# A change to a kernel

A Trainium2 kernel in raw Bass. Each change is traced through the code before it is run; then its result is given, and at the end why.

## The inputs

The reference program's inputs, by name, type and shape:

~~~text
L0_attn_hidden_states: float32 [1, 1024, 512]
L0_attn_qkv_w: float32 [12288, 512]
L0_attn_out_w: float32 [512, 4096]
L0_attn_gate_w: float32 [4096, 512]
L0_attn_norm_w: float32 [4096]
L0_ffn_w1: float32 [1376, 512]
L0_ffn_w3: float32 [1376, 512]
L0_ffn_w2: float32 [512, 1376]
L0_ffn_lora_A1: float32 [16, 512]
L0_ffn_lora_B1: float32 [1376, 16]
L0_ffn_lora_A3: float32 [16, 512]
L0_ffn_lora_B3: float32 [1376, 16]
L0_ffn_lora_A2: float32 [16, 1376]
L0_ffn_lora_B2: float32 [512, 16]
L1_attn_w_qkv: float32 [1536, 512]
L1_attn_q_ln_w: float32 [512]
L1_attn_q_ln_b: float32 [512]
L1_attn_k_ln_w: float32 [512]
L1_attn_k_ln_b: float32 [512]
L1_attn_w_out: float32 [512, 512]
L1_ffn_inter_w: float32 [512, 2048]
L1_ffn_inter_b: float32 [2048]
L1_ffn_output_w: float32 [2048, 512]
L1_ffn_output_b: float32 [512]
~~~

## The kernel

This version passes the check below. Parts that the changes do not touch are left out, as marked.

~~~python
import concourse.bass as bass
from concourse import mybir
from contextlib import ExitStack
F32 = mybir.dt.float32
F32R = mybir.dt.float32r
BF16 = mybir.dt.bfloat16
ALU = mybir.AluOpType
ACT = mybir.ActivationFunctionType
AX = mybir.AxisListType
P = 128
T = 1024
NT = T // P
D = 512
KT = D // P
BANK = 512
EPS = 1e-5
H0, DH0 = 32, 128
G4 = 4
NG = H0 // G4
NC = T // P
CST = 2 * P + 2
# ... lines 22 to 30 left out
def split_hi(engine, hi, src):
    return engine.tensor_scalar(hi, src, 1.0, 0.0, ALU.mult, ALU.add)
def take_wait(nc, top, step):
    if not isinstance(step, int):
        nc.gpsimd.tensor_tensor(top["tick"][:, :], top["neg_half"][:, 0:1], top["neg_half"][:, 1:2], ALU.mult)
class Sems:
# ... lines 37 to 40 left out
        if name not in self._known:
            self._known[name] = self._nc.alloc_semaphore(name=f"{self._stage}_{name}")
        return self._known[name]
    def _clear(self):
# ... lines 45 to 88 stand in the diff
    return nc.tensor.matmul(out, w_lo, x_hi, start=False, stop=stop)
def stage_attention0(nc, top, x_dram, wqkgv, wout, cst_dram, normw_dram):
    ctx = ExitStack()
    with ctx:
        def sb(name, shape, dt=F32):
            return ctx.enter_context(nc.sbuf_tensor(f"a0_{name}", shape, dt))
        s = Sems(nc, ctx, "a0")
        ps = ctx.enter_context(nc.psum_tensor("a0_ps", [P, 8, BANK], F32))
        flat = ps[:, :, :].rearrange("p b c -> p (b c)")
# ... lines 98 to 100 left out
        xh_h, xh_l = sb("xh_h", [P, KT, T], F32R), sb("xh_l", [P, KT, T], F32R)
        raw = sb("raw", [P, W4 + 512])
        w_h, w_l = sb("w_h", [P, G4, W4], F32R), sb("w_l", [P, G4, W4], F32R)
        o_h, o_l = sb("o_h", [P, 2, 512], F32R), sb("o_l", [P, 2, 512], F32R)
        cst = sb("cst", [P, 2, CST])
        nw = sb("nw", [P, H0])
        nw_half = sb("nw_half", [P, H0])
        v_nat = sb("v_nat", [P, NT, G4 * DH0])
# ... lines 109 to 114 left out
        g_h, g_l = sb("g_h", [P, 2, T], F32R), sb("g_l", [P, 2, T], F32R)
        sq, sq_sum = sb("sq", [P, T]), sb("sq_sum", [P, T])
        ms = sb("ms", [P, NT])
        rms = sb("rms", [P, NT])
# ... lines 119 to 124 stand in the diff
        block = ctx.enter_context(nc.Block())
        PROJ = [0, 7, 10, 13]
        Q_UNIT, K_UNIT, G_UNIT = [0, 1, 0, 1], [1, 0, 1, 0], [0, 1, 0, 1]
        @block.sync
        def _(sp):
            for t in range(NT):
# ... lines 131 to 146 stand in the diff
                load_out(g, j)
                if more or j < 2:
                    sp.wait_ge(s("state_done"), g * G4 + j + 1)
                    sp.dma_start(cst[:, j % 2, :], cst_dram[g + (j + 2) // G4, (j + 2) % G4]
                                 ).then_inc(s(f"cst_in{j % 2}"), 16)
            for j in range(G4):
                step(0, j, True)
            with sp.Fori(1, NG - 1) as g:
                for j in range(G4):
                    step(g, j, True)
            for j in range(G4):
                step(NG - 1, j, False)
            sp.wait_ge(s("attn_done"), H0)
            sp.dma_start(x_again[:, :, :], x_dram.rearrange("(t p) d -> p t d", p=P)).then_inc(s("x_again_in"), 16)
        @block.gpsimd
# ... lines 162 to 174 stand in the diff
                m = g * G4 + j
                pool.wait_ge(s("rawo_in"), 16 * m + 16)
                take_wait(nc, top, g)
                split_hi(nc.gpsimd, o_h[:, j % 2, :], raw[:, W4:W4 + 512]).then_inc(s("o_hi"), 1)
# ... lines 179 to 186 stand in the diff
                    split_weights(g + 1, j)
                pool.wait_ge(s("out_done"), 8 * g + (4 if j >= 2 else 0))
                split_out(g, j)
            for j in range(G4):
                step(0, j, True)
            with pool.Fori(1, NG - 1) as g:
                for j in range(G4):
                    step(g, j, True)
            for j in range(G4):
                step(NG - 1, j, False)
            pool.wait_ge(s("ms_ready"), 1)
            nc.gpsimd.tensor_tensor(rms[:, :], ms[:, :], top["neg_half"][:, 0:NT], ALU.pow
                                    ).then_inc(s("rms_ready"), 1)
        @block.scalar
        def _(act):
            ln_scalar(nc, act, s, b)
# ... lines 203 to 206 left out
            def step(g, j, first):
                n = g * G4 + j
                done = 16 * g + PROJ[j]
                act.wait_ge(s("proj_done"), done + 1)
                if not first:
                    act.wait_ge(s("scores_done"), n)
                    act.wait_ge(s("q_decayed"), n)
                nc.scalar.activation(qT[:, :], UNIT[Q_UNIT[j]], ACT.Silu).then_inc(s("q_ready"), 1)
                act.wait_ge(s("proj_done"), done + 2)
                nc.scalar.activation(kT[:, :], UNIT[K_UNIT[j]], ACT.Silu).then_inc(s("k_ready"), 1)
                if not first:
                    square(n)
                if j == 0:
                    for i in range(4):
                        act.wait_ge(s("proj_done"), done + 3 + i)
                        nc.scalar.activation(v_nat[:, 2 * i:2 * i + 2, :].rearrange("p a b -> p (a b)"),
                                             UNIT[i % 2], ACT.Silu).then_inc(s("v_ready"), 1)
                act.wait_ge(s("proj_done"), done + (7 if j == 0 else 3))
                if not first:
                    act.wait_ge(s("gated"), n)
                nc.scalar.activation(th[:, :], UNIT[G_UNIT[j]], ACT.Tanh, scale=0.5).then_inc(s("gate_ready"), 1)
            for j in range(G4):
                step(0, j, j == 0)
            with act.Fori(1, NG) as g:
                for j in range(G4):
                    step(g, j, False)
            square(H0)
        @block.vector
# ... lines 235 to 243 stand in the diff
            def states(n, jp):
                dve.wait_ge(s("updates_done"), n)
                nc.vector.tensor_copy(state[:, 0, :], TU[:, 0:P]).then_inc(s("state_step"), 1)
                for c in range(1, NC - 1):
                    dve.wait_ge(s("state_step"), (NC - 2) * (n - 1) + c)
                    nc.vector.scalar_tensor_tensor(
                        out=state[:, c, :], in0=state[:, c - 1, :], scalar=cst[:, jp % 2, CST - 1:CST],
                        in1=TU[:, c * P:(c + 1) * P], op0=ALU.mult, op1=ALU.add
                    ).then_inc(s("state_step" if c < NC - 2 else "state_done"), 1)
            def gate(n, jp, pairs):
                nwcol = nw_half[:, n - 1:n] if isinstance(n, int) else nw_half[:, bass.ds(n - 1, 1)]
                dve.wait_ge(s("gate_ready"), n)
                dve.wait_ge(s("squared"), n)
                nc.vector.scalar_tensor_tensor(out=gt[:, :], in0=th[:, :], scalar=1.0, in1=SC,
                                               op0=ALU.add, op1=ALU.mult).then_inc(s("gated"), 1)
                dve.wait_ge(s("sq_added"), n - 1)
                nc.vector.tensor_tensor(sq_sum[:, :], sq_sum[:, :], sq[:, :], ALU.add).then_inc(s("sq_added"), 1)
# ... lines 261 to 263 left out
                nc.vector.tensor_scalar(g_h[:, jp % 2, :], gt[:, :], nwcol, None, ALU.mult).then_inc(s("g_hi"), 1)
                dve.wait_ge(s("g_hi"), n)
                nc.vector.scalar_tensor_tensor(out=g_l[:, jp % 2, :], in0=gt[:, :], scalar=nwcol,
                                               in1=g_h[:, jp % 2, :], op0=ALU.mult, op1=ALU.subtract
                                               ).then_inc(s("g_ready"), 1)
            def add_out(pair):
                dve.wait_ge(s("out_added"), 4 * pair)
                for i in range(4):
                    dve.wait_ge(s("out_done"), 4 * pair + i + 1)
                    a = acc[:, 2 * i:2 * i + 2, :].rearrange("p a b -> p (a b)")
                    nc.vector.tensor_tensor(a, a, UNIT[(i + 1) % 2], ALU.add).then_inc(s("out_added"), 1)
            def step(g, j, first):
                n = g * G4 + j
                jp = (j - 1) % G4
                if not first:
# ... lines 279 to 281 left out
                dve.wait_ge(s(f"cst_in{j % 2}"), 32 * g + 16 * (j // 2) + 16)
                nc.vector.tensor_tensor(heads_of(qdT[:, :]), heads_of(qT[:, :]),
                                        cst[:, j % 2:j % 2 + 1, P:2 * P].to_broadcast([P, NC, P]), ALU.mult
                                        ).then_inc(s("q_decayed"), 1)
                if j == 2 or (j == 0 and not first):
                    add_out(2 * g - (j == 0))
                dve.wait_ge(s("keys_turned"), n + 1)
                nc.vector.tensor_scalar(k_nat[:, :, :].rearrange("p c d -> p (c d)"), TU,
                                        cst[:, j % 2, 2 * P:2 * P + 1], None, ALU.mult
                                        ).then_inc(s("k_nat_ready"), 1)
                dve.wait_ge(s("scores_done"), n + 1)
                nc.vector.tensor_tensor(sd[:, :, :], heads_of(SC),
                                        cst[:, j % 2:j % 2 + 1, 0:P].to_broadcast([P, NC, P]), ALU.mult
                                        ).then_inc(s("sd_ready"), 1)
            for j in range(G4):
                step(0, j, j == 0)
            with dve.Fori(1, NG) as g:
                for j in range(G4):
                    step(g, j, False)
            states(H0, G4 - 1)
            gate(H0, G4 - 1, None)
            add_out(2 * NG - 1)
            dve.wait_ge(s("sq_summed"), 1)
            nc.vector.tensor_scalar(ms[:, :], SC[:, 0:NT], 1.0 / (H0 * DH0), EPS, ALU.mult, ALU.add
# ... lines 306 to 309 left out
            for t in range(NT):
                nc.vector.scalar_tensor_tensor(out=x[:, t, :], in0=acc[:, t, :], scalar=rms[:, t:t + 1],
                                               in1=x_again[:, t, :], op0=ALU.mult, op1=ALU.add).then_inc(s("x_out"), 1)
            dve.wait_ge(s("x_out"), NT)
# ... lines 314 to 323 stand in the diff
                        last = mm3(nc, UNIT[unit][:, q], w_h[:, j, w], w_l[:, j, w], xh_h[:, k, q], xh_l[:, k, q],
                                   k == 0, k == KT - 1)
                last.then_inc(s("proj_done"), 1)
            def project_v(i):
                for a in range(2):
                    t = slice((2 * i + a) * P, (2 * i + a + 1) * P)
                    out = UNIT[i % 2][:, a * BANK:(a + 1) * BANK]
                    for k in range(KT):
                        last = mm3(nc, out, xh_h[:, k, t], xh_l[:, k, t], w_h[:, k, 3 * 512:], w_l[:, k, 3 * 512:],
                                   k == 0, k == KT - 1)
                last.then_inc(s("proj_done"), 1)
            def output(i):
                for a in range(2):
                    t = slice((2 * i + a) * P, (2 * i + a + 1) * P)
                    out = UNIT[(i + 1) % 2][:, a * BANK:(a + 1) * BANK]
# ... lines 339 to 353 left out
            def update(n, jp):
                pe.wait_ge(s("k_nat_ready"), n)
                for c in range(NC - 1):
                    last = nc.tensor.matmul(TU[:, c * P:(c + 1) * P], k_nat[:, c, :],
                                            v_nat[:, c, jp * DH0:(jp + 1) * DH0], start=True, stop=True)
                last.then_inc(s("updates_done"), 1)
            def attend(n, jp):
# ... lines 361 to 363 left out
                for c in range(NC):
                    q = slice(c * P, (c + 1) * P)
                    last = nc.tensor.matmul(SC[:, q], v_nat[:, c, jp * DH0:(jp + 1) * DH0], sd[:, c, :],
# ... lines 367 to 370 left out
            def score(n, first):
                pe.wait_ge(s("k_ready"), n + 1)
                if not first:
                    pe.wait_ge(s("state_done"), n)
                for c in range(NC):
                    q = slice(c * P, (c + 1) * P)
                    last = nc.tensor.transpose(TU[:, q], kT[:, q], ident[:, :])
                last.then_inc(s("keys_turned"), 1)
                if not first:
                    pe.wait_ge(s("gated"), n)
                for c in range(NC):
                    q = slice(c * P, (c + 1) * P)
                    last = nc.tensor.matmul(SC[:, q], kT[:, q], qT[:, q], start=True, stop=True)
                last.then_inc(s("scores_done"), 1)
# ... lines 385 to 391 stand in the diff
                    elif j == 1 and group0:
# ... lines 393 to 399 stand in the diff
                        pe.wait_ge(s("gate_ready"), n)
                    else:
                        pe.wait_ge(s("out_added"), 8 * g + (0 if j == 1 else 4))
                project(K_UNIT[j], j, 512)
                if not first:
                    attend(n, jp)
                if j == 0:
                    pe.wait_ge(s("w_ready"), n + G4)
# ... lines 408 to 418 left out
                project(G_UNIT[j], j, 1024)
                if j == 0 and not first:
# ... lines 421 to 423 left out
                score(n, first)
            for j in range(G4):
                step(0, j, j == 0, True)
            with pe.Fori(1, NG) as g:
                for j in range(G4):
                    step(g, j, False, False)
            update(H0, G4 - 1)
            attend(H0, G4 - 1)
# ... lines 432 to 438 left out
def stage_ffn0(nc, top, w1_dram, w3_dram, w2_dram, lora_a_dram, lora_b2_dram):
    ctx = ExitStack()
    with ctx:
        def sb(name, shape, dt=F32):
            return ctx.enter_context(nc.sbuf_tensor(f"f0_{name}", shape, dt))
        s = Sems(nc, ctx, "f0")
        ps = ctx.enter_context(nc.psum_tensor("f0_ps", [P, 8, BANK], F32))
        H1, H3, DELTA, OUT = ps[:, 0, :], ps[:, 1, :], ps[:, 2, :], 4
        xh_h, xh_l = sb("xh_h", [P, KT, T], F32R), sb("xh_l", [P, KT, T], F32R)
        WC = 512 + P
        raw = {w: sb(f"raw{w}", [P, WC]) for w in (1, 3, 2)}
        w_h = {w: sb(f"w{w}_h", [P, WC], F32R) for w in (1, 3, 2)}
        w_l = {w: sb(f"w{w}_l", [P, 512], F32R) for w in (1, 3, 2)}
        w2m = sb("w2m", [P, D])
        la = sb("la", [P, 2, KT, LR])
        la_h, la_l = sb("la_h", [P, 2, KT, LR], F32R), sb("la_l", [P, 2, KT, LR], F32R)
# ... lines 455 to 458 left out
        silu = sb("silu", [P, BANK])
        g = sb("g", [P, BANK])
        g_h, g_l = sb("g_h", [P, BANK], F32R), sb("g_l", [P, BANK], F32R)
        x = top["x"]
        b = dict(top, ps=ps, xh_h=xh_h, xh_l=xh_l, xn=sb("xn", [P, 2, D]))
        block = ctx.enter_context(nc.Block())
        LO = slice(32, 64)
        LO_S = slice(64, 96)
# ... lines 467 to 470 left out
        def _(sp):
# ... lines 472 to 476 left out
            for half in range(2):
                for w in (1, 2, 3):
                    load(w, 0, half * NF0)
                with sp.Fori(1, NF0) as f:
                    for w in (1, 2, 3):
# ... lines 482 to 487 stand in the diff
            pool.wait_ge(s("la_hi"), 1)
            nc.gpsimd.tensor_tensor(la_l[:, :, :, :].rearrange("p a b c -> p (a b c)"),
                                    la[:, :, :, :].rearrange("p a b c -> p (a b c)"),
                                    la_h[:, :, :, :].rearrange("p a b c -> p (a b c)"), ALU.subtract
                                    ).then_inc(s("la_split"), 1)
# ... lines 493 to 495 left out
            nc.gpsimd.tensor_tensor(b2_st[LO, :], b2[LO, :], b2_st[LO, :], ALU.subtract).then_inc(s("b2_split"), 1)
            pool.wait_ge(s("b2_split"), 1)
            def split(w, step):
                pool.wait_ge(s(f"raw{w}_in"), 16 * step + 16)
                pool.wait_ge(s(f"h{w}_done"), step)
                take_wait(nc, top, step)
                split_hi(nc.gpsimd, w_h[w][:, :], raw[w][:, :]).then_inc(s(f"w{w}_hi"), 1)
                pool.wait_ge(s(f"w{w}_hi"), step + 1)
                nc.gpsimd.tensor_tensor(w_h[w][LO_S, 512:WC], raw[w][LO_S, 512:WC], w_h[w][LO_S, 512:WC],
                                        ALU.subtract).then_inc(s(f"w{w}_lora"), 1)
                pool.wait_ge(s(f"w{w}_lora"), step + 1)
                nc.gpsimd.tensor_tensor(w_l[w][:, :], raw[w][:, 0:512], w_h[w][:, 0:512], ALU.subtract
                                        ).then_inc(s(f"w{w}_split"), 1)
            def split_a2(step):
# ... lines 510 to 512 left out
                split_hi(nc.gpsimd, w_h[2][:, 512:WC], raw[2][:, 512:WC]).then_inc(s("a2_hi"), 1)
                pool.wait_ge(s("a2_hi"), step + 1)
                nc.gpsimd.tensor_tensor(w_h[2][LO_S, 512:WC], raw[2][LO_S, 512:WC], w_h[2][LO_S, 512:WC],
                                        ALU.subtract).then_inc(s("a2_split"), 1)
                pool.wait_ge(s("a2_split"), step + 1)
            def split_w2(step):
                pool.wait_ge(s("w2_merged"), step + 1)
                pool.wait_ge(s("out_step"), step)
                take_wait(nc, top, step)
                split_hi(nc.gpsimd, w_h[2][:, 0:512], w2m[:, :]).then_inc(s("w2_hi"), 1)
# ... lines 523 to 531 stand in the diff
                split_w2(step)
                split(3, step + 1)
            turn(0)
            with pool.Fori(1, 2 * NF0 - 1) as step:
# ... lines 536 to 539 left out
        def _(act):
            ln_scalar(nc, act, s, b)
            for i in range(2):
                act.wait_ge(s("low_done"), i + 1)
                nc.scalar.activation(low[:, i, :], flat(ps[0:LR, 2 * i:2 * i + 2, :]), ACT.Copy, scale=LORA_SCALE
# ... lines 545 to 553 left out
        def _(dve):
            ln_vector(nc, dve, s, b)
            for i in range(2):
# ... lines 557 to 559 left out
                nc.vector.tensor_tensor(low_st[LO, i, :], low[LO, i, :], low_st[LO, i, :], ALU.subtract
                                        ).then_inc(s("low_split"), 1)
            def merge(step):
# ... lines 563 to 565 left out
                nc.vector.scalar_tensor_tensor(out=w2m[:, :], in0=DELTA, scalar=LORA_SCALE, in1=raw[2][:, 0:512],
                                               op0=ALU.mult, op1=ALU.add).then_inc(s("w2_merged"), 1)
            def product(step):
# ... lines 569 to 571 left out
                nc.vector.tensor_tensor(g[:, :], silu[:, :], H3, ALU.mult).then_inc(s("g_made"), 1)
# ... lines 573 to 575 left out
                nc.vector.tensor_tensor(g_l[:, :], g[:, :], g_h[:, :], ALU.subtract).then_inc(s("g_split"), 1)
            for half in range(2):
# ... lines 578 to 583 left out
                for i in range(4):
                    t = 4 * half + i
                    nc.vector.tensor_tensor(x[:, t, :], x[:, t, :], ps[:, OUT + i, :], ALU.add
                                            ).then_inc(s("out_added"), 1)
# ... lines 588 to 603 stand in the diff
                q = slice(half * BANK, (half + 1) * BANK)
                for k in range(KT):
                    c = slice(k * P, (k + 1) * P)
                    mm3(nc, bank, w_h[w][:, c], w_l[w][:, c], xh_h[:, k, q], xh_l[:, k, q], k == 0, False)
                nc.tensor.matmul(bank, w_h[w][0:LR, 512:WC], low_st[:, (w - 1) // 2, q], start=False, stop=True
                                 ).then_inc(s(f"h{w}_done"), 1)
            def out(start, stop, step):
                pe.wait_ge(s("g_split"), step)
                pe.wait_ge(s("w2_split"), step)
                for i in range(4):
                    t = slice(i * P, (i + 1) * P)
                    last = mm3(nc, ps[:, OUT + i, :], g_h[:, t], g_l[:, t], w_h[2][:, 0:512], w_l[2][:, :],
                               start, stop)
                last.then_inc(s("out_step"), 1)
            def step(n, half, out_start, out_stop):
# ... lines 619 to 621 left out
                if out_start is not None:
# ... lines 623 to 625 left out
                nc.tensor.matmul(DELTA, w_h[2][0:LR, 512:WC], b2_st[:, :], start=True, stop=True
# ... lines 627 to 639 left out
def stage_attention1(nc, top, a):
    ctx = ExitStack()
    with ctx:
        def sb(name, shape, dt=F32):
            return ctx.enter_context(nc.sbuf_tensor(f"a1_{name}", shape, dt))
# ... lines 645 to 651 left out
def attention1_qkv(nc, top, q2, k2, v1, w_dram, ln_dram):
    ctx = ExitStack()
    with ctx:
        def sb(name, shape, dt=F32):
            return ctx.enter_context(nc.sbuf_tensor(f"a1q_{name}", shape, dt))
        s = Sems(nc, ctx, "a1q")
        ps = ctx.enter_context(nc.psum_tensor("a1q_ps", [P, 8, BANK], F32))
        xh_h, xh_l = sb("xh_h", [P, KT, T], F32R), sb("xh_l", [P, KT, T], F32R)
        raw = sb("raw", [P, KT * D])
        w_h, w_l = sb("w_h", [P, 2, KT * D], F32R), sb("w_l", [P, 2, KT * D], F32R)
# ... lines 662 to 666 left out
        b = dict(top, ps=ps, xh_h=xh_h, xh_l=xh_l, xn=sb("xn", [P, 2, D]))
# ... lines 668 to 674 left out
        def _(sp):
            for c in range(3):
                if c:
                    sp.wait_ge(s("w_split"), c)
                sp.dma_start(raw[:, :], w_dram[c]).then_inc(s("raw_in"), 16)
# ... lines 680 to 683 left out
        def _(pool):
            def split(c):
                pool.wait_ge(s("raw_in"), 16 * c + 16)
                split_hi(nc.gpsimd, w_h[:, c % 2, :], raw[:, :]).then_inc(s("w_hi"), 1)
                pool.wait_ge(s("w_hi"), c + 1)
                nc.gpsimd.tensor_tensor(w_l[:, c % 2, :], raw[:, :], w_h[:, c % 2, :], ALU.subtract
                                        ).then_inc(s("w_split"), 1)
            def scale_shift(m):
                pool.wait_ge(s("normed"), m + 1)
                c, r = m // NT, m % R
                nc.gpsimd.tensor_tensor(cl[:, r, :], cl[:, r, :], wb[:, 2 * c, :], ALU.mult).then_inc(s("scaled"), 1)
# ... lines 695 to 702 stand in the diff
                if m < QK:
                    r = m % R
                    pool.wait_ge(s("stats"), m + 1)
                    nc.gpsimd.tensor_scalar(ve[:, r:r + 1], mv[:, r, 1:2], 1.0, EPS, ALU.mult, ALU.add
                                            ).then_inc(s("ve"), 1)
                    pool.wait_ge(s("ve"), m + 1)
                    nc.gpsimd.tensor_tensor(rs[:, r:r + 1], ve[:, r:r + 1], top["neg_half"][:, 0:1], ALU.pow
# ... lines 710 to 712 left out
                if m == NT + 1:
                    pool.wait_ge(s("proj_done"), NT)
                    split(2)
        @block.scalar
        def _(act):
            ln_scalar(nc, act, s, b)
            for m in range(QK):
                act.wait_ge(s("shifted"), m + 1)
                nc.scalar.copy(half(m, 0).bitcast(F32R), by_head(cl[:, m % R, :])).then_inc(s("hi"), 1)
        @block.vector
        def _(dve):
            nc.vector.memset(v1[:, :, :, DH1:DH1 + 1], 1.0).then_inc(s("ones"), 1)
            ln_vector(nc, dve, s, b)
            def normalise(m):
                r = m % R
                dve.wait_ge(s("rs"), m + 1)
                nc.vector.tensor_scalar(cl[:, r, :], cl[:, r, :], mv[:, r, 0:1], rs[:, r:r + 1],
                                        ALU.subtract, ALU.mult).then_inc(s("normed"), 1)
            def low_half(m):
                dve.wait_ge(s("hi"), m + 1)
                nc.vector.tensor_tensor(half(m, 1).bitcast(F32R), by_head(cl[:, m % R, :]), half(m, 0),
                                        ALU.subtract).then_inc(s("lo"), 1)
            for m in range(3 * NT):
                r = m % R
                dve.wait_ge(s("proj_done"), m + 1)
                if m < QK:
                    if m >= R:
                        dve.wait_ge(s("lo"), m - R + 1)
                    nc.vector.tensor_scalar(cl[:, r, :], ps[:, m % 8, :], CLIP, -CLIP, ALU.min, ALU.max
# ... lines 742 to 745 left out
                    nc.vector.bn_aggr(mv[:, r, :], st[:, r, :]).then_inc(s("stats"), 1)
                else:
                    nc.vector.tensor_scalar(v1[:, m % NT, :, 0:DH1], by_head(ps[:, m % 8, :]), CLIP, -CLIP,
# ... lines 749 to 752 left out
                    low_half(m - 3)
            dve.wait_ge(s("lo"), QK)
            dve.wait_ge(s("clipped"), 3 * NT)
# ... lines 756 to 764 stand in the diff
                    pe.wait_ge(s("clipped"), m - 7)
                for k in range(KT):
                    w = slice(k * D, (k + 1) * D)
                    last = mm3(nc, ps[:, m % 8, :], xh_h[:, k, t], xh_l[:, k, t], w_h[:, c % 2, w], w_l[:, c % 2, w],
                               k == 0, k == KT - 1)
# ... lines 770 to 774 left out
def attention1_heads(nc, top, q2, k2, v1, attn, a):
    ctx = ExitStack()
    with ctx:
        def sb(name, shape, dt=F32):
            return ctx.enter_context(nc.sbuf_tensor(f"a1h_{name}", shape, dt))
        s = Sems(nc, ctx, "a1h")
        ps = ctx.enter_context(nc.psum_tensor("a1h_ps", [P, 8, BANK], F32))
        two = lambda i: ps[:, i:i + 2, :].rearrange("p a b -> p (a b)")
        S = [two(0), two(2)]
        M = [ps[:, 4, :], ps[:, 5, :]]
        R = [ps[:, 0, :], ps[:, 2, :]]
# ... lines 786 to 790 left out
        KTs = [sb(f"KT{i}", [ROWS, T], F32R) for i in range(4)]
# ... lines 792 to 803 left out
        AUG = slice(QROW, ROWS)
        GROUPS = H1 // 4
        PIECES = [(t, 0, (t + 1) * P) for t in range(4)]
        for t in range(4, NT):
            PIECES += [(t, 0, BANK), (t, 1, (t - 3) * P)]
# ... lines 809 to 858 left out
        def _(act):
            act.wait_ge(s("const_in"), 48)
            nc.scalar.copy(mask[:, :, :], maskf[:, :, :]).then_inc(s("act_const"), 1)
            nc.scalar.copy(identb[:, :], ident[:, :]).then_inc(s("act_const"), 1)
            def stacks(pairs, e):
                act.wait_ge(s("turned"), 2 * pairs + 1)
                nc.scalar.copy(QT[e][0:QROW, :], S[0][0:QROW, :]).then_inc(s("stacks_first"), 1)
                act.wait_ge(s("turned"), 2 * pairs + 2)
                nc.scalar.copy(KTs[e][0:QROW, :], S[1][0:QROW, :]).then_inc(s("stacks_first"), 1)
# ... lines 868 to 873 left out
            def take_output(i):
# ... lines 875 to 877 left out
                nc.scalar.copy(osb[:, :], O).then_inc(s("o_taken"), 1)
# ... lines 879 to 895 left out
        def _(dve):
# ... lines 897 to 914 left out
            def sum_rows(i, half):
# ... lines 916 to 918 left out
                nc.vector.tensor_reduce(orow[:, 4 * half:4 * half + 4, :],
                                        R[half].rearrange("p (t c d) -> p t d c", t=4, c=4)[:, :, 0:V1, :],
                                        AX.X, ALU.add).then_inc(s("rows_summed"), 1)
            def scale_rows(i):
# ... lines 923 to 926 left out
                nc.vector.tensor_tensor(attn[:, :, cols], orow[:, :, 0:DH1], rsum[:, :, :].to_broadcast([P, NT, DH1]),
                                        ALU.mult).then_inc(s("rows_scaled"), 1)
# ... lines 929 to 971 left out
        def _(pe):
# ... lines 973 to 1044 left out
            def step(i, e, g, first=False, ahead=2, turning=True):
# ... lines 1046 to 1048 left out
                if e % 2 == 0 and turning:
# ... lines 1050 to 1052 left out
                    drained = [[(s(f"stacks_{n}"), 2 * pair + 3 + kt) for n in ("first", "second")] for kt in range(2)]
# ... lines 1054 to 1092 left out
def attention1_out(nc, top, attn, w_dram):
    ctx = ExitStack()
    with ctx:
        def sb(name, shape, dt=F32):
            return ctx.enter_context(nc.sbuf_tensor(f"a1o_{name}", shape, dt))
        s = Sems(nc, ctx, "a1o")
        ps = ctx.enter_context(nc.psum_tensor("a1o_ps", [P, 8, BANK], F32))
        t_h, t_l = sb("t_h", [P, KT, T], F32R), sb("t_l", [P, KT, T], F32R)
        raw = sb("raw", [P, KT * D])
        w_h, w_l = sb("w_h", [P, KT * D], F32R), sb("w_l", [P, KT * D], F32R)
# ... lines 1103 to 1106 left out
        def _(sp):
            sp.dma_start(raw[:, :], w_dram).then_inc(s("raw_in"), 16)
        @block.gpsimd
        def _(pool):
            pool.wait_ge(s("raw_in"), 16)
            split_hi(nc.gpsimd, w_h[:, :], raw[:, :]).then_inc(s("w_hi"), 1)
            pool.wait_ge(s("w_hi"), 1)
            nc.gpsimd.tensor_tensor(w_l[:, :], raw[:, :], w_h[:, :], ALU.subtract).then_inc(s("w_split"), 1)
        @block.scalar
        def _(act):
            for t in range(NT):
                act.wait_ge(s("turned"), t + 1)
                nc.scalar.copy(t_h[:, :, t * P:(t + 1) * P], bank(t)).then_inc(s("hi"), 1)
        @block.vector
        def _(dve):
            for t in range(NT):
                dve.wait_ge(s("hi"), t + 1)
                nc.vector.tensor_tensor(t_l[:, :, t * P:(t + 1) * P], bank(t), t_h[:, :, t * P:(t + 1) * P],
                                        ALU.subtract).then_inc(s("lo"), 1)
            for t in range(NT):
                dve.wait_ge(s("out_done"), t + 1)
                nc.vector.tensor_tensor(x[:, t, :], x[:, t, :], ps[:, t, :], ALU.add).then_inc(s("added"), 1)
            dve.wait_ge(s("added"), NT)
        @block.tensor
        def _(pe):
            for t in range(NT):
                for k in range(KT):
                    last = nc.tensor.transpose(ps[:, t, k * P:(k + 1) * P], attn[:, t, k * P:(k + 1) * P],
# ... lines 1135 to 1137 left out
            for t in range(NT):
                pe.wait_ge(s("lo"), t + 1)
                q = slice(t * P, (t + 1) * P)
                for k in range(KT):
                    w = slice(k * D, (k + 1) * D)
                    last = mm3(nc, ps[:, t, :], t_h[:, k, q], t_l[:, k, q], w_h[:, w], w_l[:, w],
                               k == 0, k == KT - 1)
                last.then_inc(s("out_done"), 1)
def stage_ffn1(nc, top, w1_dram, w2_dram, b1_dram, b2_dram, out_dram):
    ctx = ExitStack()
    with ctx:
        def sb(name, shape, dt=F32):
            return ctx.enter_context(nc.sbuf_tensor(f"f1_{name}", shape, dt))
        s = Sems(nc, ctx, "f1")
        ps = ctx.enter_context(nc.psum_tensor("f1_ps", [P, 8, BANK], F32))
        OUT = 4
        xh_h, xh_l = sb("xh_h", [P, KT, T], F32R), sb("xh_l", [P, KT, T], F32R)
        raw = {w: sb(f"raw{w}", [P, 2, 512]) for w in (1, 2)}
        w_h = {w: sb(f"w{w}_h", [P, 2, 512], F32R) for w in (1, 2)}
        w_l = {w: sb(f"w{w}_l", [P, 2, 512], F32R) for w in (1, 2)}
        b1 = sb("b1", [P, NF1])
        b2 = sb("b2", [P, D])
        h = sb("h", [P, 2, BANK])
        h_h, h_l = sb("h_h", [P, 2, BANK], F32R), sb("h_l", [P, 2, BANK], F32R)
        x = top["x"]
        b = dict(top, ps=ps, xh_h=xh_h, xh_l=xh_l, xn=sb("xn", [P, 2, D]))
# ... lines 1164 to 1186 left out
        def _(pool):
            def split(w, turn, i, used=None):
                pool.wait_ge(s(f"raw{w}_in{i}"), 16 * turn + 16)
                if used is not None:
                    pool.wait_ge(s(used), 2 * turn + i - 1)
                take_wait(nc, top, turn)
                split_hi(nc.gpsimd, w_h[w][:, i, :], raw[w][:, i, :]).then_inc(s(f"w{w}_hi"), 1)
# ... lines 1194 to 1204 stand in the diff
                nc.gpsimd.tensor_tensor(x[:, t, :], x[:, t, :], b2[:, :], ALU.add).then_inc(s("b2_added"), 1)
            with pool.Fori(1, NF1) as turn:
                for i in range(2):
                    split(1, turn, i, "h_done")
                    split(2, turn, i, "out_step")
        @block.scalar
        def _(act):
            ln_scalar(nc, act, s, b)
            act.wait_ge(s("b_in"), 32)
            def gelu(n, i, bias):
                act.wait_ge(s("h_done"), n + 1)
                if not (isinstance(n, int) and n < 2):
                    act.wait_ge(s("h_split"), n - 1)
                nc.scalar.activation(h[:, i, :], ps[:, i, :], ACT.Gelu_apprx_tanh, bias=bias
# ... lines 1219 to 1226 left out
        def _(dve):
            ln_vector(nc, dve, s, b)
            def split(n, i):
                dve.wait_ge(s("h_ready"), n + 1)
                if not (isinstance(n, int) and n < 2):
                    dve.wait_ge(s("out_step"), n - 1)
                nc.vector.tensor_copy(h_h[:, i, :], h[:, i, :]).then_inc(s("h_hi"), 1)
                dve.wait_ge(s("h_hi"), n + 1)
                nc.vector.tensor_tensor(h_l[:, i, :], h[:, i, :], h_h[:, i, :], ALU.subtract).then_inc(s("h_split"), 1)
            for half in range(2):
                for i in range(2):
                    split(i + half * NF1, i)
                with dve.Fori(1, PAIRS) as f2:
                    for i in range(2):
                        split(2 * f2 + i + half * NF1, i)
                dve.wait_ge(s("out_step"), (half + 1) * NF1)
                dve.wait_ge(s("b2_added"), NT)
                for i in range(4):
                    t = 4 * half + i
                    nc.vector.tensor_tensor(x[:, t, :], x[:, t, :], ps[:, OUT + i, :], ALU.add
# ... lines 1247 to 1254 stand in the diff
                    pe.wait_ge(s("h_ready"), n - 1)
                q = slice(half * BANK, (half + 1) * BANK)
                for k in range(KT):
                    c = slice(k * P, (k + 1) * P)
                    last = mm3(nc, ps[:, i, :], w_h[1][:, i, c], w_l[1][:, i, c], xh_h[:, k, q], xh_l[:, k, q],
                               k == 0, k == KT - 1)
                last.then_inc(s("h_done"), 1)
            def out(n, i, start, stop):
                pe.wait_ge(s("h_split"), n)
                pe.wait_ge(s("w2_split"), n)
                for j in range(4):
                    t = slice(j * P, (j + 1) * P)
                    last = mm3(nc, ps[:, OUT + j, :], h_h[:, i, t], h_l[:, i, t], w_h[2][:, i, :], w_l[2][:, i, :],
                               start, stop)
                last.then_inc(s("out_step"), 1)
            for half in range(2):
                n0 = half * NF1
                hidden(n0, half, 0)
                if half:
                    out(n0, 1, False, True)
# ... lines 1275 to 1280 stand in the diff
                        hidden(2 * f2 + i + n0, half, i)
                        out(2 * f2 + i + n0, 1 - i, False, False)
            out(2 * NF1, 1, False, True)
def program(nc, a, out):
    ctx = ExitStack()
    with ctx:
        def sb(name, shape, dt=F32):
            return ctx.enter_context(nc.sbuf_tensor(name, shape, dt))
        top = {
# ... lines 1290 to 1296 stand in the diff
        stage_attention1(nc, top, a)
        stage_ffn1(nc, top, a["f1_w1"], a["f1_w2"], a["f1_b1"], a["f1_b2"], out)
def decays():
# ... lines 1300 to 1310 left out
    return c.astype(np.float32).reshape(NG, G4, P, CST)
# ... lines 1312 to 1327 left out
def arrange(inputs):
    import numpy as np
    f = {k: np.asarray(v) for k, v in inputs.items()}
    qkv = f["L0_attn_qkv_w"].reshape(NG, G4, 3, DH0, KT, P)
    gate = f["L0_attn_gate_w"].reshape(NG, G4, DH0, KT, P)
    across = lambda w: w.transpose(0, 1, 4, 3, 2).reshape(NG, G4, P, 512)
    v = qkv[:, :, 2].transpose(0, 3, 4, 1, 2).reshape(NG, KT, P, 512)
# ... lines 1335 to 1340 left out
    def hidden_tiles(w, lora_b):
        t = pad(w).reshape(NF0, P, KT, P).transpose(0, 3, 2, 1).reshape(NF0, P, 512)
# ... lines 1343 to 1346 left out
    lora_a = [stacked(f[n], LR).reshape(LR, KT, P).transpose(2, 1, 0) for n in ("L0_ffn_lora_A1", "L0_ffn_lora_A3")]
    return {
# ... lines 1349 to 1353 left out
        "a1_wqkv": f["L1_attn_w_qkv"].T.reshape(KT, P, 3, D).transpose(2, 1, 0, 3).reshape(3, P, KT * D),
        "a1_ln": np.stack([f[f"L1_attn_{n}"] for n in ("q_ln_w", "q_ln_b", "k_ln_w", "k_ln_b")]),
        "a1_wout": f["L1_attn_w_out"].T.reshape(KT, P, D).transpose(1, 0, 2).reshape(P, KT * D),
# ... lines 1357 to 1381 left out
~~~

## The check

Each version is built for the chip and then run in the instruction-level simulator with its race detector on. The run must end, and the outputs must be finite and agree with the reference within bounds. A version can fail by a data race, a semaphore race, a deadlock, NaN or inf, wrong values, a read of memory that it has not written, or a refusal by the build. The simulator fills memory that was never written with NaN and refuses most reads of bytes that still belong to an earlier tile.

## Change 1, to the kernel above

~~~diff
--- before.py
+++ after.py
@@ -45,44 +45,53 @@
         self._nc.clear_and_free_semaphores(list(self._known.values()))
         self._nc.all_engine_barrier()
 def ln_vector(nc, dve, s, b, x_ready=None):
-    for t in range(NT):
+    ahead = 3
+    def stats(t):
         if x_ready is not None:
             dve.wait_ge(*x_ready(t))
         nc.vector.bn_stats(b["stats"][:, t, :], b["x"][:, t, :]).then_inc(s("ln_stats"), 1)
         dve.wait_ge(s("ln_stats"), t + 1)
         nc.vector.bn_aggr(b["meanvar"][:, t, :], b["stats"][:, t, :]).then_inc(s("ln_meanvar"), 1)
-    dve.wait_ge(s("ln_rstd"), 2)
+    for t in range(ahead):
+        stats(t)
+    for t in range(NT):
+        if t + ahead < NT:
+            stats(t + ahead)
+        dve.wait_ge(s("ln_hi"), t + 1)
+        nc.vector.tensor_tensor(b["xh_l"][:, :, t * P:(t + 1) * P],
+                                b["ps"][:, t, :].rearrange("p (k q) -> p k q", k=KT),
+                                b["xh_h"][:, :, t * P:(t + 1) * P], ALU.subtract).then_inc(s("ln_lo"), 1)
+def ln_gpsimd(nc, pool, s, b, t):
+    one = slice(t, t + 1)
+    pool.wait_ge(s("ln_meanvar"), t + 1)
+    nc.gpsimd.tensor_scalar(b["var_eps"][:, one], b["meanvar"][:, t, 1:2], 1.0, EPS, ALU.mult, ALU.add
+                            ).then_inc(s("ln_var_eps"), 1)
+    pool.wait_ge(s("ln_var_eps"), t + 1)
+    nc.gpsimd.tensor_tensor(b["rstd"][:, one], b["var_eps"][:, one], b["neg_half"][:, one], ALU.pow
+                            ).then_inc(s("ln_rstd"), 1)
+    pool.wait_ge(s("ln_rstd"), t + 1)
+    nc.gpsimd.tensor_scalar(b["shift"][:, one], b["meanvar"][:, t, 0:1], b["rstd"][:, one], -1.0, ALU.mult, ALU.mult
+                            ).then_inc(s("ln_shift"), 1)
+def ln_scalar(nc, act, s, b):
     for t in range(NT + 1):
         if t < NT:
+            act.wait_ge(s("ln_shift"), t + 1)
             if t >= 2:
-                dve.wait_ge(s("ln_transposed"), t - 1)
-            nc.vector.tensor_scalar(b["xn"][:, t % 2, :], b["x"][:, t, :], b["meanvar"][:, t, 0:1],
-                                    b["rstd"][:, t:t + 1], ALU.subtract, ALU.mult).then_inc(s("ln_normed"), 1)
+                act.wait_ge(s("ln_transposed"), t - 1)
+            nc.scalar.activation(b["xn"][:, t % 2, :], b["x"][:, t, :], ACT.Identity, bias=b["shift"][:, t:t + 1],
+                                 scale=b["rstd"][:, t:t + 1]).then_inc(s("ln_normed"), 1)
         if t >= 1:
             u = t - 1
-            dve.wait_ge(s("ln_hi"), u + 1)
-            nc.vector.tensor_tensor(b["xh_l"][:, :, u * P:(u + 1) * P],
-                                    b["ps"][:, u, :].rearrange("p (k q) -> p k q", k=KT),
-                                    b["xh_h"][:, :, u * P:(u + 1) * P], ALU.subtract).then_inc(s("ln_lo"), 1)
-def ln_gpsimd(nc, pool, s, b):
-    pool.wait_ge(s("ln_meanvar"), NT)
-    nc.gpsimd.tensor_scalar(b["var_eps"][:, :], b["meanvar"][:, :, 1], 1.0, EPS, ALU.mult, ALU.add
-                            ).then_inc(s("ln_rstd"), 1)
-    pool.wait_ge(s("ln_rstd"), 1)
-    nc.gpsimd.tensor_tensor(b["rstd"][:, :], b["var_eps"][:, :], b["neg_half"][:, 0:NT], ALU.pow
-                            ).then_inc(s("ln_rstd"), 1)
-def ln_tensor(nc, pe, s, b):
-    for t in range(NT):
+            act.wait_ge(s("ln_transposed"), u + 1)
+            nc.scalar.copy(b["xh_h"][:, :, u * P:(u + 1) * P],
+                           b["ps"][:, u, :].rearrange("p (k q) -> p k q", k=KT)).then_inc(s("ln_hi"), 1)
+def ln_tensor(nc, pe, s, b, tiles):
+    for t in tiles:
         pe.wait_ge(s("ln_normed"), t + 1)
         for k in range(KT):
             last = nc.tensor.transpose(b["ps"][:, t, k * P:(k + 1) * P], b["xn"][:, t % 2, k * P:(k + 1) * P],
                                        b["ident"][:, :])
         last.then_inc(s("ln_transposed"), 1)
-def ln_scalar(nc, act, s, b):
-    for t in range(NT):
-        act.wait_ge(s("ln_transposed"), t + 1)
-        nc.scalar.copy(b["xh_h"][:, :, t * P:(t + 1) * P],
-                       b["ps"][:, t, :].rearrange("p (k q) -> p k q", k=KT)).then_inc(s("ln_hi"), 1)
 def mm3(nc, out, w_hi, w_lo, x_hi, x_lo, start, stop):
     nc.tensor.matmul(out, w_hi, x_hi, start=start, stop=False)
     nc.tensor.matmul(out, w_hi, x_lo, start=False, stop=False)
@@ -119,6 +128,7 @@
         ones = sb("ones", [P, 1])
         x = acc = top["x"]
         x_again = v_nat
+        early = [v_nat[:, 4 * i:4 * i + 4, :].rearrange("p a b -> p (a b)") for i in range(2)]
         b = dict(top, ps=ps, xh_h=xh_h, xh_l=xh_l, xn=gt[:, :].rearrange("p (a b) -> p a b", a=2))
         ident = top["ident"]
         heads_of = lambda ap: ap.rearrange("p (c q) -> p c q", c=NC)
@@ -131,16 +141,18 @@
                 sp.dma_start(x[:, t, :], x_dram[t * P:(t + 1) * P, :]).then_inc(s("x_in"), 16)
             sp.dma_start(ident[:, :], top["ident_dram"]).then_inc(s("ident_in"), 16)
             sp.dma_start(nw[:, :], normw_dram).then_inc(s("nw_in"), 16)
-            def load_weights(g, j):
-                sp.wait_ge(s("w_ready"), g * G4 + j)
+            def load_weights(g, j, split=None):
+                sp.wait_ge(s("w_ready"), g * G4 + j if split is None else split)
                 sp.dma_start(raw[:, 0:W4], wqkgv[g, j]).then_inc(s("raw_in"), 16)
             def load_out(g, j):
                 sp.wait_ge(s("o_ready"), g * G4 + j)
                 sp.dma_start(raw[:, W4:W4 + 512], wout[g, j]).then_inc(s("rawo_in"), 16)
-            for j in range(G4):
-                load_weights(0, j)
-                if j < 2:
-                    sp.dma_start(cst[:, j, :], cst_dram[0, j]).then_inc(s(f"cst_in{j}"), 16)
+            load_weights(0, 0)
+            for j in (1, 2):
+                sp.dma_start(early[j - 1], wqkgv[0, j]).then_inc(s(f"early_in{j}"), 16)
+            load_weights(0, 3, 1)
+            for j in range(2):
+                sp.dma_start(cst[:, j, :], cst_dram[0, j]).then_inc(s(f"cst_in{j}"), 16)
             def step(g, j, more):
                 if more:
                     load_weights(g + 1, j)
@@ -162,13 +174,13 @@
         def _(pool):
             nc.gpsimd.memset(top["neg_half"][:, :], -0.5).then_inc(s("pool_const"), 1)
             pool.wait_ge(s("pool_const"), 1)
-            ln_gpsimd(nc, pool, s, b)
             def split_weights(g, j):
                 m = g * G4 + j
-                pool.wait_ge(s("raw_in"), 16 * m + 16)
+                nth = 1 if isinstance(m, int) and m == 0 else m - 1
+                pool.wait_ge(s("raw_in"), 16 * nth)
                 take_wait(nc, top, g)
                 split_hi(nc.gpsimd, w_h[:, j, :], raw[:, 0:W4]).then_inc(s("w_hi"), 1)
-                pool.wait_ge(s("w_hi"), m + 1)
+                pool.wait_ge(s("w_hi"), nth)
                 nc.gpsimd.tensor_tensor(w_l[:, j, :], raw[:, 0:W4], w_h[:, j, :], ALU.subtract
                                         ).then_inc(s("w_ready"), 1)
             def split_out(g, j):
@@ -179,8 +191,11 @@
                 pool.wait_ge(s("o_hi"), m + 1)
                 nc.gpsimd.tensor_tensor(o_l[:, j % 2, :], raw[:, W4:W4 + 512], o_h[:, j % 2, :], ALU.subtract
                                         ).then_inc(s("o_ready"), 1)
-            for j in range(G4):
-                split_weights(0, j)
+            for t in range(NT):
+                ln_gpsimd(nc, pool, s, b, t)
+                if t == 3:
+                    split_weights(0, 0)
+            split_weights(0, 3)
             def step(g, j, more):
                 pool.wait_ge(s("proj_done"), 16 * g + [7, 10, 13, 16][j])
                 if more:
@@ -235,9 +250,16 @@
         def _(dve):
             nc.vector.memset(ones[:, :], 1.0).then_inc(s("dve_const"), 1)
             nc.vector.memset(sq_sum[:, :], 0.0).then_inc(s("dve_const"), 1)
+            ln_vector(nc, dve, s, b, lambda t: (s("x_in"), 16 * (t + 1)))
+            dve.wait_ge(s("w_ready"), 1)
+            for j in (1, 2):
+                dve.wait_ge(s(f"early_in{j}"), 16)
+                nc.vector.tensor_copy(w_h[:, j, :], early[j - 1]).then_inc(s("early_hi"), 1)
+                dve.wait_ge(s("early_hi"), j)
+                nc.vector.tensor_tensor(w_l[:, j, :], early[j - 1], w_h[:, j, :], ALU.subtract
+                                        ).then_inc(s("w_ready"), 1)
             dve.wait_ge(s("nw_in"), 16)
             nc.vector.tensor_scalar(nw_half[:, :], nw[:, :], 0.5, None, ALU.mult).then_inc(s("dve_const"), 1)
-            ln_vector(nc, dve, s, b, lambda t: (s("x_in"), 16 * (t + 1)))
             dve.wait_ge(s("ln_normed"), NT)
             nc.vector.memset(acc[:, :, :], 0.0).then_inc(s("dve_const"), 1)
             dve.wait_ge(s("dve_const"), 4)
@@ -314,10 +336,12 @@
         @block.tensor
         def _(pe):
             pe.wait_ge(s("ident_in"), 16)
-            ln_tensor(nc, pe, s, b)
-            pe.wait_ge(s("ln_lo"), NT)
-            def project(unit, j, c0):
+            def project(unit, j, c0, first=False):
                 for half in range(2):
+                    if first:
+                        ln_tensor(nc, pe, s, b, range(4 * half, 4 * half + 4))
+                        pe.wait_ge(s("ln_lo"), 4 * half + 4)
+                        pe.wait_ge(s("w_ready"), 1)
                     q = slice(half * BANK, (half + 1) * BANK)
                     for k in range(KT):
                         w = slice(c0 + k * P, c0 + (k + 1) * P)
@@ -385,7 +409,8 @@
             def step(g, j, first, group0):
                 n = g * G4 + j
                 jp = (j - 1) % G4
-                pe.wait_ge(s("w_ready"), n + 1)
+                if not first:
+                    pe.wait_ge(s("w_ready"), n + 1)
                 if not first:
                     if j in (0, 2):
                         pe.wait_ge(s("k_ready"), n)
@@ -393,7 +418,7 @@
                         pe.wait_ge(s("v_ready"), 4)
                     else:
                         pe.wait_ge(s("out_added"), 8 * g + (-1 if j == 1 else 3))
-                project(Q_UNIT[j], j, 0)
+                project(Q_UNIT[j], j, 0, first)
                 if not first:
                     update(n, jp)
                     if j in (0, 2) or (j == 1 and group0):
@@ -482,6 +507,8 @@
                         load(w, f, f + half * NF0)
         @block.gpsimd
         def _(pool):
+            for t in range(4):
+                ln_gpsimd(nc, pool, s, b, t)
             pool.wait_ge(s("la_in"), 16)
             split_hi(nc.gpsimd, la_h[:, :, :, :].rearrange("p a b c -> p (a b c)"),
                      la[:, :, :, :].rearrange("p a b c -> p (a b c)")).then_inc(s("la_hi"), 1)
@@ -523,9 +550,10 @@
                 pool.wait_ge(s("w2_hi"), step + 1)
                 nc.gpsimd.tensor_tensor(w_l[2][:, :], w2m[:, :], w_h[2][:, 0:512], ALU.subtract
                                         ).then_inc(s("w2_split"), 1)
+            for t in range(4, NT):
+                ln_gpsimd(nc, pool, s, b, t)
             split(1, 0)
             split(3, 0)
-            ln_gpsimd(nc, pool, s, b)
             def turn(step):
                 split_a2(step)
                 split(1, step + 1)
@@ -588,16 +616,17 @@
             dve.wait_ge(s("out_added"), NT)
         @block.tensor
         def _(pe):
-            ln_tensor(nc, pe, s, b)
-            pe.wait_ge(s("la_split"), 1)
-            pe.wait_ge(s("ln_lo"), NT)
-            for i in range(2):
-                for half in range(2):
-                    q = slice(half * BANK, (half + 1) * BANK)
+            for half in range(2):
+                ln_tensor(nc, pe, s, b, range(4 * half, 4 * half + 4))
+                pe.wait_ge(s("la_split"), 1)
+                pe.wait_ge(s("ln_lo"), 4 * half + 4)
+                q = slice(half * BANK, (half + 1) * BANK)
+                for i in range(2):
                     for k in range(KT):
                         last = mm3(nc, ps[0:LR, 2 * i + half, :], la_h[:, i, k, :], la_l[:, i, k, :],
                                    xh_h[:, k, q], xh_l[:, k, q], k == 0, k == KT - 1)
-                last.then_inc(s("low_done"), 1)
+                    if half:
+                        last.then_inc(s("low_done"), 1)
             pe.wait_ge(s("low_split"), 2)
             pe.wait_ge(s("b2_split"), 1)
             def hidden(w, bank, half):
@@ -695,8 +724,10 @@
                 pool.wait_ge(s("scaled"), m + 1)
                 nc.gpsimd.tensor_tensor(cl[:, r, :], cl[:, r, :], wb[:, 2 * c + 1, :], ALU.add
                                         ).then_inc(s("shifted"), 1)
-            split(0)
-            ln_gpsimd(nc, pool, s, b)
+            for t in range(NT):
+                ln_gpsimd(nc, pool, s, b, t)
+                if t == 1:
+                    split(0)
             split(1)
             pool.wait_ge(s("wb_in"), 64)
             for m in range(QK + 1):
@@ -756,9 +787,11 @@
             dve.wait_ge(s("ones"), 1)
         @block.tensor
         def _(pe):
-            ln_tensor(nc, pe, s, b)
-            pe.wait_ge(s("ln_lo"), NT)
+            ln_tensor(nc, pe, s, b, range(2))
             for m in range(3 * NT):
+                if m < NT:
+                    ln_tensor(nc, pe, s, b, range(m + 2, min(m + 3, NT)))
+                    pe.wait_ge(s("ln_lo"), m + 1)
                 c, t = m // NT, slice((m % NT) * P, (m % NT + 1) * P)
                 pe.wait_ge(s("w_split"), c + 1)
                 if m >= 8:
@@ -1194,11 +1227,14 @@
                 pool.wait_ge(s(f"w{w}_hi"), 2 * turn + i + 1)
                 nc.gpsimd.tensor_tensor(w_l[w][:, i, :], raw[w][:, i, :], w_h[w][:, i, :], ALU.subtract
                                         ).then_inc(s(f"w{w}_split"), 1)
+            for t in range(4):
+                ln_gpsimd(nc, pool, s, b, t)
             split(1, 0, 0)
+            for t in range(4, NT):
+                ln_gpsimd(nc, pool, s, b, t)
             split(1, 0, 1)
             split(2, 0, 0)
             split(2, 0, 1)
-            ln_gpsimd(nc, pool, s, b)
             pool.wait_ge(s("b_in"), 32)
             pool.wait_ge(s("ln_normed"), NT)
             for t in range(NT):
@@ -1247,8 +1283,8 @@
                                             ).then_inc(s("out_added"), 1)
         @block.tensor
         def _(pe):
-            ln_tensor(nc, pe, s, b)
-            pe.wait_ge(s("ln_lo"), NT)
+            ln_tensor(nc, pe, s, b, range(4))
+            pe.wait_ge(s("ln_lo"), 4)
             def hidden(n, half, i):
                 pe.wait_ge(s("w1_split"), n + 1)
                 if not (isinstance(n, int) and n < 2):
@@ -1275,6 +1311,9 @@
                 hidden(n0 + 1, half, 1)
                 if half:
                     pe.wait_ge(s("out_added"), 4)
+                else:
+                    ln_tensor(nc, pe, s, b, range(4, NT))
+                    pe.wait_ge(s("ln_lo"), NT)
                 out(n0 + 1, 0, True, False)
                 with pe.Fori(1, PAIRS) as f2:
                     for i in range(2):
@@ -1290,7 +1329,7 @@
             "x": sb("x", [P, NT, D]), "ident": sb("ident", [P, P]),
             "ident_dram": a["ident_in"], "neg_half": sb("neg_half", [P, 32]), "tick": sb("tick", [P, 1]),
             "stats": sb("stats", [P, NT, 6]), "meanvar": sb("meanvar", [P, NT, 2]),
-            "var_eps": sb("var_eps", [P, NT]), "rstd": sb("rstd", [P, NT]),
+            "var_eps": sb("var_eps", [P, NT]), "rstd": sb("rstd", [P, NT]), "shift": sb("shift", [P, NT]),
         }
         stage_attention0(nc, top, a["x_in"], a["a0_wqkgv"], a["a0_wout"], a["a0_cst"], a["a0_normw"])
         stage_ffn0(nc, top, a["f0_w1"], a["f0_w3"], a["f0_w2"], a["f0_lora_a"], a["f0_lora_b2"])
~~~

### Trace

1. The hunks in order.
 - `ln_vector`: now does `stats(t)` three tiles ahead plus `ln_lo`. `ln_gpsimd`: per tile, writing `var_eps`, `rstd` and the new `shift`. `ln_scalar`: now writes `xn` (Identity with scale and bias) and `xh_h`. `ln_tensor`: takes a tile list.
 - attention0: `early` aliases `v_nat`. Weights 1 and 2 arrive by `early_in1/2` and DVE splits them, sharing `w_ready` with gpsimd. `raw_in` and `w_hi` are renumbered by `nth`. The first project interleaves transposes.
 - ffn0: gpsimd order changes; `low_done` loops are swapped to half-major.
 - attention1_qkv: transposes run two tiles ahead of the projection.
 - ffn1: transposes 4..7 move after `hidden(1)`.
 - program: `shift` [P, NT] is added, 32 bytes per partition.

2. LN values. `shift` = mean * rstd * -1, so `x*rstd + shift` equals `(x-mean)*rstd`. The Trainium skill's page on ScalarE gives func(scale*in + bias) with per-partition pointers for both, so the operands are legal. `shift[:, t]` is written before ACT reads it, closed by `act.wait_ge(s("ln_shift"), t + 1)`. That count also implies `rstd` and `meanvar`, because gpsimd waits on `ln_meanvar` and on its own `ln_var_eps` and `ln_rstd`.

3. Is `xn` overwritten too early? ACT tile 2 waits `ln_transposed` 1, tile 7 waits 6. Slot 7%2 last held tile 5, whose transposes bring the count to 6. This holds on every trip.

4. Can the LN pipeline stall? DVE issues stats 0,1,2, then stats(3) before waiting `ln_hi` 1. Stats(4) needs tile 0 copied. ACT copies tile 0 in trip 1, needing `ln_shift` 2 and `ln_transposed` 1. In general stats(t) needs the copy of tile t-4, done in ACT trip t-3, which needs `ln_shift` t-2. No cycle inside the chain; stats(7) needs tile 3 copied, so four transposes suffice.

5. attention0, PE. Half 0: transposes 0..3, then `ln_lo` 4. ACT copies tile 3 in trip 4, after the tile 4 activation, which needs `ln_shift` 5. Gpsimd reaches that after `split_weights(0, 0)`, which waits only `raw_in` 16. Sync has no wait above 0 before that DMA. So the chain moves. Half 1 transposes 4..7, then `ln_lo` 8.

6. Banks there: is Q's half 0 product overwritten by transposes into banks 4-7? It goes to `UNIT[0][:, 0:512]`. The lines defining UNIT are left out, so its banks cannot be read; only a placement of UNIT[0] in the upper four banks would harm. The printed lines do not show such a placement.

7. `w_ready` with two producers. The first increment must be `split_weights(0, 0)`: DVE waits `dve.wait_ge(s("w_ready"), 1)`, and the gpsimd split of 3 needs `raw_in` 32, whose DMA sync holds for `w_ready` 1. Increments 2 to 4 come from DVE (j=1, j=2) and gpsimd (j=3) in any order. Could PE's wait for 2 in step(0,1) be met by weight 3 alone? PE in step(0,0) passes `pe.wait_ge(s("w_ready"), n + G4)`, value 4, before the v projections. Four is reached only with all four increments, so the later 2, 3 and 4 waits are settled already. Before it, the Q and K projections read only `w_h[:, 0]`, covered by the wait for 1.

8. Sync's next `load_weights(1, 0)` waits `w_ready` 4, so again all four. Renumbering: m=0 gives nth 1, m=3 gives 2, m=4 gives 3; DMAs reach 16, 32, 48 and `w_hi` 1, 2, 3. Within the Fori, `m - 1` continues the same sequence. `raw` is overwritten by weight 3 only after `w_ready` 1, which sits on the subtract that reads `raw` last.

9. `early`: 4 x 512 = 2048 columns; `w_h[:, k, 3 * 512:]` as a 512-wide operand makes W4 2048 too. Each DMA has its own semaphore, so DVE's wait for 16 is exact. ACT writes `v_nat` after `proj_done` 3, which PE posts after `w_ready` 4, after both DVE splits. The subtract waits `early_hi` j before reading `w_h`. DVE and gpsimd write different `w_h` rows j.

10. DVE tail: `nw_half` moves after the splits, and `dve_const` still totals four before `dve.wait_ge(s("dve_const"), 4)`. The `acc` memset overwrites `x` that ACT now reads; `dve.wait_ge(s("ln_normed"), NT)` covers the reader, since ACT posts it. `gt` as `xn`: DVE passed `ln_hi` 8, implying all transposes were done.

11. ffn0. Half 0 writes banks 0 and 2 after `ln_lo` 4 (tiles 0..3 drained); transposes use 4-7; half 1 writes 1 and 3 after `ln_lo` 8. `low_done` 1 follows i=0 half 1. The skill's TensorE page says matmuls complete in program order, so bank 0 is finished as well. ACT then reads banks 0-1 while PE writes bank 3: distinct banks. Gpsimd does tiles 0..3, `la`, b2, then 4..7; the printed waits for `la` and b2 depend on loads and its own counts. Lines 493 to 495 are left out.

12. attention1_qkv. m=0: transposes 0,1, then 2, needing `ln_normed` 3, hence `ln_shift` 3, after `split(0)`, which waits only its load. Then `ln_lo` 1, `w_split` 1, and bank 0 is written. m=5 transposes tile 7; m=6 gives range(8,8) and m=7 range(9,8), both empty. Bank m is written after `ln_lo` m+1, and pending transposes sit in m+1 and m+2. m=8 keeps its `clipped` wait. DVE finishes `ln_vector` before `proj_done`, while PE takes no DVE clip wait below m=8: no cycle.

13. ffn1. `hidden(0)` and `hidden(1)` use banks 0,1 and columns of half 0, all under `ln_lo` 4. `hidden(1)` needs `w1_split` 2, which gpsimd posts after LN 4..7; by step 4 that requires only four transposes, so PE need not have moved on. Transposes 4..7 then fill banks 4-7, `ln_lo` 8 drains them, and `out(..., True, False)` starts there. ACT begins gelu after its LN loop, before PE's `out` needs `h_split`. Gpsimd's `x += b2` waits `ln_normed` 8, now ACT's last read of `x`.

14. Weighing. No ordering hole or cycle appears. The riskiest change is the shared `w_ready`, where DVE and gpsimd increments are unordered between 1 and 4; it is closed by PE's and sync's waits for 4, the full total. Remaining risks are a detector strict about two producers, and the hidden UNIT layout. The forecast is a pass.

Verdict before the run: it passes the check (chance of passing: 75 in 100).

### Result

The version failed with a semaphore race.

~~~text
SemaphoreRace: DVE (I-653) waits for semaphore $100 a0_x_in >= 16, which can be met by SP (I-52) (incremented it to 16) and also by SP (I-58) (incremented it to 112): on hardware the wait may pass after either.
~~~

## Trying a fix

The message names DVE's wait for `a0_x_in >= 16`, the one in `stats(0)`. SP (I-52) took the count to 16; SP (I-58) took it to 112, seven DMAs' worth. SP issues all eight `x` loads with no wait between them, and each adds 16 to one semaphore, so increments of later tiles can fill the count before tile 0 has landed. The old kernel used the same counts, but DVE first passed `dve.wait_ge(s("nw_in"), 16)`, whose DMA SP queues behind every `x` load. Moving `ln_vector` above that wait set the race off. A repair that keeps the early statistics must make each wait mean its own tile. Restoring the order would hold all statistics for the last load, so each tile gets its own semaphore, as `early_in1` and `early_in2` have.

~~~diff
--- before.py
+++ after.py
@@ -139,5 +139,5 @@
         def _(sp):
             for t in range(NT):
-                sp.dma_start(x[:, t, :], x_dram[t * P:(t + 1) * P, :]).then_inc(s("x_in"), 16)
+                sp.dma_start(x[:, t, :], x_dram[t * P:(t + 1) * P, :]).then_inc(s(f"x_in{t}"), 16)
             sp.dma_start(ident[:, :], top["ident_dram"]).then_inc(s("ident_in"), 16)
             sp.dma_start(nw[:, :], normw_dram).then_inc(s("nw_in"), 16)
@@ -251,5 +251,5 @@
             nc.vector.memset(ones[:, :], 1.0).then_inc(s("dve_const"), 1)
             nc.vector.memset(sq_sum[:, :], 0.0).then_inc(s("dve_const"), 1)
-            ln_vector(nc, dve, s, b, lambda t: (s("x_in"), 16 * (t + 1)))
+            ln_vector(nc, dve, s, b, lambda t: (s(f"x_in{t}"), 16))
             dve.wait_ge(s("w_ready"), 1)
             for j in (1, 2):
~~~

Each `x_in{t}` receives exactly one DMA's 16, so no other increment can meet its wait. ACT's read of `x` stays ordered through `ln_meanvar` and `ln_shift`. The stage takes seven more semaphores, which should fit. A left-out line that waits on `x_in` would now deadlock, though none is likely. The first fault may also have hidden one in the shared `w_ready` or in the left-out `UNIT` layout. A pass is the likelier outcome. Chance of passing: 79 in 100.

The patched version passed the check.

The run confirms that a semaphore for each tile removes the race, and that no second fault showed in `w_ready` or the `UNIT` layout; the patched version was not run on a chip. The patch cures the fault: only the load of tile t can supply the 16 on `x_in{t}`. It keeps the early statistics and adds no order beyond that of each load before its own statistics, at the price of seven more semaphores. The printed lines show no other place to mend.

## Why change 1 failed

The Trainium skill's DMA page gives the rule: with several DMAs in flight on one semaphore, early engine completions of a later one can fill the count. The same page says that an increment lands only after every earlier write from its SDMA engine. So if `nw` and the `x` tiles all spread over 16 engines, the full `nw_in` count implied every tile. On a chip `bn_stats` could read part of tile 0 before it lands.

The trace in hindsight. No step examined `x_in`. Step 1 did not list the moved call, and step 10 came nearest: it says that "`nw_half` moves after the splits" and, for that move, checks only the `dve_const` total. It did not list the wait on `nw_in`, which moved with it.

Step 8 noted the chaining that saves `raw_in`, where sync waits on `w_ready` before the next load, and step 9 noted the separate `early_in` semaphores. The same test applied to the unchained loop over `x_in` would have found the fault.

Step 14's "No ordering hole" is therefore false. The shared `w_ready` that it called riskiest stands unchanged in the patched version, so the check accepts it there.

To carry over. When a change moves reads ahead of a wait on a later DMA, check whether that wait was what made a shared DMA semaphore safe: while several loads spread over DMA engines are in flight on one semaphore, a wait for a partial count does not tell which of them have landed.
